# A change to a kernel

A Trainium2 kernel in raw Bass. Each change is traced through the code before it is run; then its result is given, and at the end why.

## The inputs

From the reference program:

~~~python
kernel_name = 'mk_xattn_seq_d2_seqx_r8_8b004c'
~~~

The reference program's inputs, by name, type and shape:

~~~text
x: float32 [4, 256, 160]
ctx_2048: float32 [4, 1601, 256]
fside_Bx4x4_0: float32 [4, 4, 4]
fside_S_0: float32 [256]
L0_xattn_w_q: float32 [160, 160]
L0_xattn_w_k: float32 [256, 160]
L0_xattn_w_v: float32 [256, 160]
L0_xattn_w_k_ip: float32 [256, 160]
L0_xattn_w_v_ip: float32 [256, 160]
L0_xattn_w_out: float32 [160, 160]
L0_xattn_b_out: float32 [160]
L1_xattn_W_q: float32 [160, 160]
L1_xattn_W_k: float32 [256, 160]
L1_xattn_W_v: float32 [256, 160]
L1_xattn_W_k_ip: float32 [256, 160]
L1_xattn_W_v_ip: float32 [256, 160]
L1_xattn_W_out: float32 [160, 160]
L1_xattn_b_out: float32 [160]
~~~

## The kernel

This version passes the check below. Parts that the changes do not touch are left out, as marked.

~~~python
from contextlib import ExitStack
import numpy as np
import concourse.bass as bass
from concourse import mybir
F32 = mybir.dt.float32
BF16 = mybir.dt.bfloat16
F16 = mybir.dt.float16
U32 = mybir.dt.uint32
ALU = mybir.AluOpType
ACT = mybir.ActivationFunctionType
AX = mybir.AxisListType
P = 128
B, S, D, C = 4, 256, 160, 256
H, DH = 20, 8
TOK = 1601
IP = (8, 4)
TXT = (TOK - IP[0], TOK - IP[1])
NT = (TOK + P - 1) // P
NPAD = NT * P
NK = 1600
PAIRS = H // 2
G = B * PAIRS
NH = S // P
U = B * NH
VW = (9, 13)
AT = 14
XW = AT + C + AT
RING = 4
KROWS = 96
Q_PART = (0, 0, 0, 1, 1, 2)
K_RUNS = ((0, 3), (3, 2), (5, 1))
SCALE = float(DH) ** -0.5
# ... lines 33 to 36 left out
KSEG = ((0, 0, 128, 0, 0), (1, 0, 32, 0, 16), (1, 32, 96, 1, 0), (2, 0, 64, 1, 12))
def build(nc, x, ctx_in, bbox, spatial, w, consts, out):
    top = ExitStack()
    with top:
        def sbuf(name, shape, dt, stack=top):
            return stack.enter_context(nc.sbuf_tensor(name, shape, dt))
        KS = [nc.dram_tensor(f"k_parts_{l}", [H, B, 3, DH, NK], BF16).ap() for l in range(2)]
        QS = [nc.dram_tensor(f"q_parts_{l}", [H, 6, DH, B, S], BF16).ap() for l in range(2)]
        VS = [nc.dram_tensor("v_cols_0", [PAIRS, B, P, NT, 2 * VW[0]], F32).ap(),
              nc.dram_tensor("v_cols_1", [PAIRS, B, P, 2 * NT * 2 * VW[1]], F16).ap()]
        ps_x = top.enter_context(nc.psum_tensor("ps_x", [P, 2, 512], F32))
        ps_y = top.enter_context(nc.psum_tensor("ps_y", [P, 2, 512], F32))
        ps_t = top.enter_context(nc.psum_tensor("ps_t", [P, 2, 512], F32))
        ps_v = top.enter_context(nc.psum_tensor("ps_v", [P, 512], F32))
        ps_n = top.enter_context(nc.psum_tensor("ps_n", [P, 512], F32))
        banks = [ps_x[:, 0], ps_x[:, 1], ps_y[:, 0], ps_y[:, 1], ps_t[:, 0], ps_t[:, 1], ps_v[:, :], ps_n[:, :]]
        K = dict(
            ident=sbuf("ident", [P, P], F32), identb=sbuf("identb", [P, P], BF16), fold=sbuf("fold", [P, 2 * VW[0]], F32),
            xq=sbuf("xq", [P, U, D], F32),
            ipT=sbuf("ipT", [P, 2, B, IP[0]], F32),
            eh=sbuf("eh", [P, B, NT, XW], F16), el=sbuf("el", [P, B, NT, XW], F16),
            inv=sbuf("inv", [P, 3, B], F32),
            res=sbuf("res", [P, G * NH * 2 * VW[1]], F32),
            n2=sbuf("n2", [P, G, 4], F32),
            kb=sbuf("kb", [P, RING, NPAD], BF16),
            qb=sbuf("qb", [P, RING, 2 * S], BF16),
        )
        for layer in range(2):
            with ExitStack() as st:
# ... lines 66 to 71 stand in the diff
                    sc=sbuf(f"sc_{layer}", [P, U, H * n], F32, st),
                    base=sbuf(f"base_{layer}", [P, U, D], F32, st),
                )
                if not layer:
                    L.update(mask=sbuf("mask", [P, U, 1, n], F32, st), vaug=sbuf("vaug", [P, PAIRS, NT, 2, VW[0]], F32, st),
                             vcut=sbuf("vcut", [P, PAIRS, 2, NT, 2, VW[1]], F16, st),
                             v1_sent=st.enter_context(nc.semaphore("v1_sent")), v_sent=st.enter_context(nc.semaphore("v_sent")))
# ... lines 79 to 88 stand in the diff
    W = H * IP[layer]
    return ((0, min(P, W)),) + (((P, W),) if W > P else ())
CHUNK_AT = ({0: (1, 3), 2: (1, 4), 3: (1, 5), 5: (1, 6), 7: (1, 7), 8: (2, 0), 10: (2, 1), 11: (2, 2)},
            {0: (1, 1), 2: (1, 2), 3: (1, 3), 5: (1, 4), 6: (1, 5), 8: (1, 6), 9: (1, 7), 11: (2, 0)})
# ... lines 93 to 101 stand in the diff
        def sem(name):
            return st.enter_context(nc.semaphore(name))
        LAST = TOK - P * (NT - 1)
        TR, KI, KC = (NT + 1) // 2, 12, 400
        ctxT = sbuf("ctxT", [P, 2, NPAD], F32)
        kp = sbuf("kp", [P, 3, 3, NK], BF16)
        vaug, vcut, v_sent = L["vaug"], L["vcut"], L["v_sent"]
# ... lines 109 to 118 left out
        weights_in, init = sem("weights_in"), sem("init")
        pool_init = sem("pool_init")
        filled = [sem(f"filled_{n}") for n in range(8)]
        freed = [sem(f"freed_{n}") for n in range(8)]
        ip_done, k0_done, k1_done, k2_done = sem("ip_done"), sem("k0_done"), sem("k1_done"), sem("k2_done")
        k_sent = sem("k_sent")
        amax_done, amax_all, bits = sem("amax_done"), sem("amax_all"), sem("bits")
        vh_done = sem("vh_done")
        centred, exp_done, sm_step = sem("centred_0"), sem("exp_done_p"), sem("sm_step")
        smax = K["res"][:, RR * KC:RR * KC + U * H]
        ssum = K["n2"][:].rearrange("p g h -> p (g h)")[:, 0:U * H]
        eh_done, el_done = sem("eh_done"), sem("el_done")
        def fills(b, n):
            return 4 * b + n // 8 + 1
        with nc.Block() as block:
            @block.sync
            def _(sp):
                def load(b):
                    src = ctx_in[b] if isinstance(b, int) else ctx_in[bass.ds(b, 1)].rearrange("a t c -> (a t) c")
                    sp.dma_start(e32[:, 0:NT - 1, :], src[0:P * (NT - 1)].rearrange("(t p) c -> p t c", p=P)).then_inc(ctx_loaded, 16)
                    sp.dma_start(e32[0:LAST, NT - 1, :], src[P * (NT - 1):TOK]).then_inc(ctx_loaded, 16)
                def send(b):
                    for m, r0, rows, l, h0 in KSEG:
                        sp.wait_ge(k2_done, KI * b + 4 * (m + 1))
                        sp.wait_ge(init, 1)
# ... lines 144 to 149 stand in the diff
                        sp.wait_ge(init, 1)
                        sp.dma_start(VS[0][:, bass.ds(b, 1), :, t0:t1].rearrange("g b p t n -> p b g (t n)"),
                                     vaug[:, :, t0:t1].rearrange("p g t i n -> p g (t i n)")).then_inc(v_sent, 16)
                    if not isinstance(b, int) or b < B - 1:
                        send_cut_v(sp, VS, L, b)
                for l in range(2):
                    sp.dma_start(wk[:, :, l * D:(l + 1) * D], w["wk"][l].rearrange("(c p) n -> p c n", p=P)).then_inc(weights_in, 16)
                    sp.dma_start(wv[:, :, l * D:(l + 1) * D], w["wv"][l].rearrange("(c p) n -> p c n", p=P)).then_inc(weights_in, 16)
                def turn(b):
                    sp.wait_ge(el_done, 2 * b)
                    sp.wait_ge(freed[TR - 1], fills(b - 1, TR - 1))
                    sp.wait_ge(init, 1)
                    load(b)
                    send(b - 1)
                turn(1)
# ... lines 165 to 171 stand in the diff
                    def bank(n):
                        if n >= 8 or not first:
                            pe.wait_ge(freed[n % 8], fills(b, n) - 1)
                        return banks[n % 8]
                    pe.wait_ge(ctx_loaded, 32 * (b + 1))
                    for n in range(TR):
                        ps = bank(n)
                        for t in range(2 * n, min(2 * n + 2, NT)):
                            for c in range(2):
                                at = ((t % 2) * 2 + c) * P
                                last = pe.transpose(ps[:, at:at + P], e32[:, t, c * P:(c + 1) * P], K["ident"][:])
# ... lines 183 to 207 left out
            def copy_transposed(eng, copy, b, n):
                nt = 2 if n < TR - 1 else 1
                eng.wait_ge(filled[n], fills(b, n))
                src = banks[n][:, 0:nt * 2 * P].rearrange("p (t c q) -> p c t q", t=nt, c=2)
                dst = ctxT[:, :, 2 * n * P:(2 * n + nt) * P].rearrange("p c (t q) -> p c t q", t=nt)
                copy(dst, src).then_inc(freed[n], 1)
            def context_part(part, rows, b, t0, t1):
                if isinstance(b, int):
                    return part[0:rows, b, t0:t1, AT:AT + C]
                return part[0:rows, bass.ds(b, 1), t0:t1, AT:AT + C].rearrange("p b t c -> p (b t) c")
            def v_pieces(n, t, rows):
                dots = banks[n % 8][0:rows, 2 * D:2 * D + IP[1]].unsqueeze(1).unsqueeze(1).to_broadcast([rows, PAIRS, 2, IP[1]])
                return ((1, [vcut[0:rows, :, c, t, :, 0:DH] for c in range(2)],
                         banks[n % 8][0:rows, D:2 * D].rearrange("p (g i d) -> p g i d", g=PAIRS, i=2)),
                        (2, [vcut[0:rows, :, c, t, :, DH + 1:VW[1]] for c in range(2)], dots))
            @block.scalar
            def _(act):
                def batch(b, first):
                    for n in range(TR) if first else (1, 3, 4, 5):
                        copy_transposed(act, nc.scalar.copy, b, n)
                    if first:
                        act.wait_ge(centred, 1)
                        nc.scalar.activation(L["sc"][:], L["sc"][:], ACT.Exp).then_inc(exp_done, 1)
                    if not first:
                        act.wait_ge(k_sent, 16 * 3 * len(KSEG) * b)
                    for n in range(KI):
# ... lines 234 to 237 left out
                        if n == 3:
# ... lines 239 to 241 left out
                            for t0, t1, rows in ((0, NT - 1, P), (NT - 1, NT, TXT[1] - P * (NT - 1))):
                                nc.scalar.activation(context_part(K["eh"], rows, b, t0, t1), e32[0:rows, t0:t1, :], ACT.Copy,
                                                     scale=scale[0:rows]).then_inc(eh_done, 1)
                    act.wait_ge(pool_init, 4)
                    if not first:
                        act.wait_ge(v_sent, 16 * 2 * b)
                        act.wait_ge(L["v1_sent"], 16 * b)
                    for t in range(NT):
                        n = TR + KI + t
                        act.wait_ge(filled[n % 8], fills(b, n))
                        rows = min(P, TXT[0] - t * P)
                        nc.scalar.copy(vaug[0:rows, :, t, :, 0:DH], banks[n % 8][0:rows, 0:D].rearrange("p (g i d) -> p g i d", g=PAIRS, i=2))
                        rows = min(P, TXT[1] - t * P)
                        for which, dst, src in v_pieces(n, t, rows):
                            last = nc.scalar.activation(dst[0], src, ACT.Copy, scale=scales[0:rows, which:which + 1].bitcast(F32))
# ... lines 257 to 261 left out
            def _(pool):
                nc.gpsimd.memset(vaug[:], 0.0)
                nc.gpsimd.memset(vcut[:], 0.0).then_inc(pool_init, 1)
                pool.wait_ge(pool_init, 1)
                for l, ones in ((0, vaug[:, :, :, :, DH]), (1, vcut[:, :, 0, :, :, DH])):
                    rows = TXT[l] - P * (NT - 1)
                    nc.gpsimd.memset(ones[:, :, 0:NT - 1], 1.0)
                    last = nc.gpsimd.memset(ones[0:rows, :, NT - 1], 1.0)
                last.then_inc(pool_init, 3)
                pool.wait_ge(amax_done, 1)
                nc.gpsimd.partition_all_reduce(amax[:, 3:4], amax[:, 2:3], P, bass.bass_isa.ReduceOp.max).then_inc(amax_all, 1)
                def batch(b):
                    pool.wait_ge(amax_done, b + 2)
                    nc.gpsimd.partition_all_reduce(amax[:, 1:2], amax[:, 0:1], P, bass.bass_isa.ReduceOp.max).then_inc(amax_all, 1)
# ... lines 276 to 286 left out
                nc.gpsimd.memset(K["qb"][:], 0.0)
                nc.gpsimd.memset(K["kb"][:, :, TXT[0]:NPAD], 0.0).then_inc(pool_init, 1)
                pool.wait_ge(pool_init, 5)
                nc.gpsimd.memset(K["kb"][KROWS:KROWS + 2, :, 0:TXT[0]], 1.0).then_inc(pool_init, 1)
                pool.wait_ge(pool_init, 6)
# ... lines 292 to 295 left out
            def _(dve):
# ... lines 297 to 309 left out
                link(softmax(nc.vector, dve, link, L, 0, L["mask"], None, smax, ssum, centred, exp_done))
                def batch(b, first):
                    for n in () if first else (0, 2, 6):
                        copy_transposed(dve, nc.vector.tensor_copy, b, n)
                    if not first:
                        dve.wait_ge(filled[7], fills(b, 31) - 4)
                    tok = slice(IP[0] - IP[1], IP[0])
                    ip = K["ipT"][:, :, b, tok] if isinstance(b, int) else K["ipT"][:, :, bass.ds(b, 1), tok].rearrange("p c b n -> p c (b n)")
                    nc.vector.tensor_copy(wv[:, :, 2 * D:2 * D + IP[1]], ip).then_inc(ip_done, 1)
                    nc.vector.tensor_reduce(amax[:, 0:1], e32[:], AX.XY, ALU.max, apply_absolute_value=True).then_inc(amax_done, 1)
                    for n in range(KI):
# ... lines 321 to 325 left out
                        if not first or n >= RR:
# ... lines 327 to 331 left out
                        if n == 1:
                            dve.wait_ge(amax_all, b + 2)
                            if not first:
                                dve.wait_ge(el_done, 2 * b)
                                dve.wait_ge(freed[7], fills(b - 1, 31))
                            if first:
# ... lines 338 to 349 left out
                            inv = K["inv"][:, :, b:b + 1] if isinstance(b, int) else K["inv"][:, :, bass.ds(b, 1)]
# ... lines 351 to 353 left out
                        if n in (5, 6):
                            t0, t1, rows = ((0, NT - 1, P), (NT - 1, NT, TXT[1] - P * (NT - 1)))[n - 5]
                            dve.wait_ge(eh_done, 2 * b + n - 4)
                            nc.vector.scalar_tensor_tensor(out=context_part(K["el"], rows, b, t0, t1), in0=e32[0:rows, t0:t1, :],
                                                           scalar=scales[0:rows, 0:1].bitcast(F32),
                                                           in1=context_part(K["eh"], rows, b, t0, t1), op0=ALU.mult, op1=ALU.subtract).then_inc(el_done, 1)
                    for t in range(NT):
                        n = TR + KI + t
                        rows = min(P, TXT[1] - t * P)
                        dve.wait_ge(vh_done, NT * b + t + 1)
                        for which, dst, src in v_pieces(n, t, rows):
                            for i in range(2):
                                last = nc.vector.scalar_tensor_tensor(out=dst[1][:, :, i], in0=src[:, :, i],
                                                                      scalar=scales[0:rows, which:which + 1].bitcast(F32),
                                                                      in1=dst[0][:, :, i], op0=ALU.mult, op1=ALU.subtract)
                        last.then_inc(freed[n % 8], 1)
# ... lines 370 to 376 stand in the diff
        def sem(name):
            return st.enter_context(nc.semaphore(f"{name}_{layer}"))
        R1 = D - P
        n = IP[layer]
        W = H * n
        CH = ((0, P), (P, D))
# ... lines 383 to 391 stand in the diff
        bias = sbuf("bias", [P, D], F32)
        mask_k = (sbuf("mask_k0", [P, W], F32), sbuf("mask_k1", [R1, W], F32))
        mask_v = tuple(sbuf(f"mask_v{i}", [b - a, D], F32) for i, (a, b) in enumerate(RC))
# ... lines 395 to 401 stand in the diff
        bv_made, bv_done, sc_made = sem("bv_made"), sem("bv_done"), sem("sc_made")
        if first:
            x, ctx_in, e32, ctx_loaded, bbox = first
            tokens = sbuf("tokens", [B * IP[0], C], F32)
            boxes = sbuf("boxes", [P, B, 4, 4], F32)
            grid = sbuf("grid", [P, 1 + NH], F32)
            cond = sbuf("cond", [P, 4, B, 4], F32)
            inside = sbuf("inside", [P, B, 4], F32)
            covered = sbuf("covered", [P, B], F32)
            boxes_in, dve_step, zeroed = sem("boxes_in"), sem("mask_step"), sem("zeroed")
            first_in, ip_turned, ip_out = sem("first_in"), sem("ip_turned"), sem("ip_out")
        NLOAD = 7 + len(RC)
# ... lines 414 to 430 stand in the diff
                load(wvi[:], w["wv_ip"][layer].rearrange("(c p) n -> p c n", p=P))
                load(mask_k[0][:], consts[f"mask_k{layer}"][0:P])
                load(mask_k[1][:], consts[f"mask_k{layer}"][P:D])
                for i, (a, b) in enumerate(RC):
                    load(mask_v[i][:], consts[f"mask_v{layer}"][a:b])
                load(L["wo"][0][:], w["wo"][layer][0:P])
                load(L["wo"][1][:], w["wo"][layer][P:D])
                load(bias[:], w["bo"][layer].partition_broadcast(P))
                if first:
                    src = ctx_in[0, 0:P * (NT - 1)].rearrange("(t p) c -> p t c", p=P)
                    sp.dma_start(e32[:, 0:NT - 1, :], src).then_inc(ctx_loaded, 16)
                    sp.wait_ge(zeroed, 1)
                    sp.dma_start(e32[0:TOK - P * (NT - 1), NT - 1, :], ctx_in[0, P * (NT - 1):TOK, :]).then_inc(ctx_loaded, 16)
                for m in range(2):
                    sp.wait_ge(cut[m], 4)
                    h0, nh = ((0, P // DH), (P // DH, R1 // DH))[m]
# ... lines 447 to 452 stand in the diff
                    pe.wait_ge(first_in, 16 * (4 + B))
                    for c in range(2):
                        last = pe.transpose(banks[7][:, c * B * IP[0]:(c + 1) * B * IP[0]], tokens[:, c * P:(c + 1) * P],
                                            K["ident"][0:B * IP[0], 0:B * IP[0]])
                    last.then_inc(ip_turned, 1)
                for u in range(U):
                    pe.transpose(banks[u // 4][:, (u % 4) * P:(u % 4 + 1) * P], K["xq"][:, u, 0:P], K["ident"][:])
# ... lines 460 to 465 stand in the diff
                for m, (c0, c1) in enumerate(CH):
                    for h in range(2):
                        ps = banks[4 + 2 * m + h][0:c1 - c0, :]
                        pe.matmul(ps, w0[:, c0:c1], xT0[:, h * 512:(h + 1) * 512], start=True, stop=False)
                        pe.matmul(ps, w1[:, c0:c1], xT1[:, h * 512:(h + 1) * 512], start=False, stop=True).then_inc(made, 1)
                pe.wait_ge(loaded, 16 * NLOAD)
                for i, (a, b) in enumerate(CH):
# ... lines 473 to 478 left out
                for b in range(B):
                    for i, (r0, r1) in enumerate(RC):
                        for c in range(2):
                            last = pe.matmul(banks[2 + b][0:r1 - r0, i * D:(i + 1) * D], ip_rep[:, c, b, r0:r1], wvi[:, c, :],
# ... lines 483 to 487 left out
                for u in range(U):
# ... lines 489 to 493 left out
            def _(act):
                if first:
# ... lines 496 to 498 left out
                for h in range(2):
                    nc.scalar.copy(xT0[:, h * 512:(h + 1) * 512], banks[h]).then_inc(xT_done, 1)
                for m in range(2):
                    for h in range(2):
                        act.wait_ge(made, 2 * m + h + 1)
                        nc.scalar.copy(qT[m][:, h * 512:(h + 1) * 512], banks[4 + 2 * m + h][0:(P, R1)[m], :]).then_inc(q_done, 1)
                act.wait_ge(kip_made, 1)
                for i, (a, b) in enumerate(CH):
                    nc.scalar.copy(kip[i][:].rearrange("p b n -> p (b n)"), banks[i][0:b - a, 0:B * n]).then_inc(kip_out, 1)
                for u in range(U):
                    act.wait_ge(sc_made, u + 1)
# ... lines 510 to 515 stand in the diff
                nc.gpsimd.tensor_tensor(L["base"][:], K["xq"][:], bias[:].unsqueeze(1).to_broadcast([P, U, D]), ALU.add)
            def cut_parts(eng, m, q):
                steps = cut[m]
                eng.tensor_copy(parts[m][:, 0], q).then_inc(steps, 1)
                eng.wait_ge(steps, 1)
                eng.tensor_tensor(r[m][:], q, parts[m][:, 0], ALU.subtract).then_inc(steps, 1)
                eng.wait_ge(steps, 2)
                eng.tensor_copy(parts[m][:, 1], r[m][:]).then_inc(steps, 1)
                eng.wait_ge(steps, 3)
                eng.tensor_tensor(parts[m][:, 2], r[m][:], parts[m][:, 1], ALU.subtract).then_inc(steps, 1)
            @block.vector
            def _(dve):
                vec = nc.vector
                if first:
# ... lines 530 to 534 left out
                    vec.memset(e32[64:P, NT - 1, :], 0.0).then_inc(zeroed, 1)
                    dve.wait_ge(boxes_in, 32)
                    for h in range(NH):
                        for c, (coord, at, op) in enumerate(((0, 0, ALU.is_le), (1, 1 + h, ALU.is_le), (2, 0, ALU.is_ge), (3, 1 + h, ALU.is_ge))):
                            last = vec.tensor_scalar(cond[:, c], boxes[:, :, :, coord], grid[:, at:at + 1], None, op)
                        link(last)
                        link(vec.tensor_tensor(cond[:, 0:2], cond[:, 0:2], cond[:, 2:4], ALU.mult))
                        link(vec.tensor_tensor(inside[:], cond[:, 0], cond[:, 1], ALU.mult))
                        vec.tensor_scalar(L["mask"][:, h:U:NH, 0, 4:8], inside[:], -NEG, NEG, ALU.mult, ALU.add)
                        link(vec.tensor_reduce(covered[:], inside[:], AX.X, ALU.max))
# ... lines 545 to 551 stand in the diff
                    last = vec.tensor_copy(ip_rep[:, c].rearrange("p b (h n) -> p b h n", n=n),
                                           K["ipT"][:, c, :, tok].unsqueeze(2).to_broadcast([P, B, H, n]))
                last.then_inc(rep_done, 1)
                dve.wait_ge(q_done, 2)
                cut_parts(vec, 0, qT[0][:])
                dve.wait_ge(loaded, 16 * NLOAD)
                dve.wait_ge(kip_out, 2)
                for i in range(2):
                    rows = CH[i][1] - CH[i][0]
                    vec.tensor_tensor(bk[i][:], kip[i][:].unsqueeze(2).to_broadcast([rows, B, H, n]),
                                      mask_k[i][:].rearrange("p (h n) -> p h n", n=n).unsqueeze(1).to_broadcast([rows, B, H, n]),
                                      ALU.mult).then_inc(bk_done, 1)
                for b in range(B):
                    dve.wait_ge(bv_made, b + 1)
                    for i, (r0, r1) in enumerate(RC):
                        last = vec.tensor_tensor(L["bv"][i][:, b, :], banks[2 + b][0:r1 - r0, i * D:(i + 1) * D], mask_v[i][:], ALU.mult)
                    last.then_inc(bv_done, 1)
                dve.wait_ge(q_done, 4)
                cut_parts(vec, 1, qT[1][:])
def attend(nc, K, L, layer, KS, QS, VSs, ps_x, ps_y, ps_t, ps_v, ps_n):
    with ExitStack() as st:
        def sbuf(name, shape, dt):
            return st.enter_context(nc.sbuf_tensor(f"{name}_{layer}", shape, dt))
        def sem(name):
            return st.enter_context(nc.semaphore(f"{name}_{layer}"))
        VS = VSs[layer]
        NV = TXT[layer]
        CUT = ((NV + 1) // 2, NV // 2)
        kb, qb = K["kb"], K["qb"]
        cols = VW[layer]
        vb = sbuf("vb", [P, 2, 1 + layer, NT, 2, cols], F16 if layer else F32)
        pe32 = sbuf("pe32", [P, 2 - layer, NT, 2 * S], F32)
        if layer:
            ph = sbuf("ph", [P, 2, NT, 2 * S], F16)
            pl = sbuf("pl", [P, 2, NT, 2 * S], F16)
            junk = sbuf("junk", [P, 2, S], F32)
        else:
            acc = sbuf("acc", [P, 2, S], F32)
        mx = sbuf("mx", [P, 2, 8], F32)
        mm = sbuf("mm", [P, 2, 4], F32)
        mn = sbuf("mn", [P, 2, 4], F32)
# ... lines 593 to 599 stand in the diff
        m_turned, m_rows = sem("m_turned"), sem("m_rows")
        st_made, exp_done = sem("st_made"), sem("exp_done")
        if layer:
            half_done, low_done, norm_made, norm_out = sem("half_done"), sem("low_done"), sem("norm_made"), sem("norm_out")
            v_placed = sem("v_placed")
        else:
            acc_made, acc_out, turned, turned_out = sem("acc_made"), sem("acc_out"), sem("turned"), sem("turned_out")
# ... lines 607 to 615 left out
        def at_least(eng, semaphore, value):
            if not isinstance(value, int) or value > 0:
                eng.wait_ge(semaphore, value)
# ... lines 619 to 625 left out
                    step(k, o)
            for s in range(G - 2, G + 2):
                step(0, s)
        def has(k, o, d):
            return not isinstance(k, int) or 0 <= o + d < G
        with nc.Block() as block:
            @block.sync
# ... lines 633 to 652 stand in the diff
                        sp.wait_ge(v_placed if layer else acc_made, s - 1)
# ... lines 654 to 661 stand in the diff
                    sp.wait_ge(L["v_sent"], 16 * 2 * B)
                    send_cut_v(sp, VSs, L, B - 1)
                with sp.Fori(1, G // 4, 1) as k:
                    for o in range(4):
                        load_v(k, o - 3)
                        load(k, o)
                for s in range(G - 3, G):
                    load_v(0, s)
                if not layer:
                    sp.wait_ge(L["v1_sent"], 16 * B)
            @block.tensor
            def _(pe):
                pe.wait_ge(ready, 2)
                def scores(k, o, c):
                    if not has(k, o, 1):
                        return
                    s, n = 4 * k + o + 1, (o + 1) % RING
                    hh, e = c // 2, c % 2
                    if c == 0:
                        pe.wait_ge(kq_loaded[n], 128 * uses(k, o + 1, RING))
                    at_least(pe, chunk_max, 8 * s + c - 1)
                    ps = (ps_x, ps_y)[c % 2]
                    k0, k1 = (0, CUT[0]) if e == 0 else (CUT[0], NV)
                    for a in range(k0, k1, 512):
                        z = min(a + 512, k1)
                        last = pe.matmul(ps[:, (a - k0) // 512, 0:z - a], qb[0:KROWS, n, hh * P:(hh + 1) * P],
                                         kb[0:KROWS, n, a:z], start=True, stop=True)
# ... lines 689 to 705 left out
                def turn_result(k, o):
# ... lines 707 to 710 left out
                    pe.wait_ge(m_rows, min(s + 1, G) if isinstance(s, int) else s + 1)
# ... lines 712 to 715 left out
                def exponents(k, o, t):
                    if not has(k, o, 0):
                        return
                    s, n = 4 * k + o, o % RING
# ... lines 720 to 723 left out
                    pe.matmul(tile_bank(o, t), kb[0:KROWS + 2, n, t * P:(t + 1) * P], qb[0:KROWS + 2, n, :],
                              start=True, stop=True).then_inc(st_made, 1)
                def products(k, o, tiles):
# ... lines 727 to 733 left out
                    for i in range(2):
                        for t in tiles:
                            r0 = 32 * (2 * i + t % 2)
                            last = pe.matmul(ps_v[r0:r0 + cols, 0:S], vb[:, n, 0, t, i, :], pe32[:, n, t, i * S:(i + 1) * S],
# ... lines 738 to 775 left out
            def _(act):
                def step(k, o):
                    s = 4 * k + o
                    def unit_out(d, hh):
# ... lines 780 to 787 left out
                        dst = dst[:, g:g + 1] if isinstance(g, int) else dst[:, bass.ds(g, 1)]
                        if not isinstance(g, int) or g >= 2:
                            act.wait_ge(norm_out, g - 1)
                        nc.scalar.activation(junk[:, hh % 2, :], ps[:, c0:c0 + C], ACT.Square, accum_out=dst)
                        dst = result_of(K, 1)[:, s + d, h, i, :] if isinstance(s, int) else \
                            result_of(K, 1)[:, bass.ds(s + d, 1), h, i, :].rearrange("p g v -> p (g v)")
                        nc.scalar.copy(dst, ps[:, v0:v0 + cols]).then_inc(norm_out, 1)
                    unit_out(-2, 3)
                    if has(k, o, -2) and not layer:
                        act.wait_ge(acc_made, s - 1)
                        nc.scalar.copy(acc[:, o % 2, :], ps_v[:, 0:S]).then_inc(acc_out, 1)
                    for t in range(NT):
                        if t in (4, 7, 10):
                            unit_out(-1, t // 3 - 1)
                        if t == MAX_AT and has(k, o, 1):
                            act.wait_ge(m_turned, s + 2)
                            nc.scalar.copy(qb[KROWS:KROWS + 2, (o + 1) % RING, :], maxima_bank(o)).then_inc(m_rows, 1)
                        if has(k, o, 0):
                            if t == 0 and (not isinstance(s, int) or s >= 2):
# ... lines 807 to 810 left out
                            act.wait_ge(st_made, NT * s + t + 1)
                            if layer and t % 2 == 0 and (not isinstance(s, int) or s >= 1):
# ... lines 813 to 818 left out
                        if t == 6 and not layer and has(k, o, -2):
                            act.wait_ge(turned, s - 1)
                            dst = result_of(K, 0).rearrange("p g h i v -> p g h (i v)")
                            dst = dst[:, s - 2] if isinstance(s, int) else dst[:, bass.ds(s - 2, 1)].rearrange("p g h n -> p (g h) n")
                            src = ps_n[:, 0:32 * NH].rearrange("p (h n) -> p h n", h=NH)[:, :, 0:2 * cols]
                            nc.scalar.copy(dst, src).then_inc(turned_out, 1)
                steps(act, step)
            @block.gpsimd
            def _(pool):
                nc.gpsimd.memset(shift[:], SHIFT[layer]).then_inc(ready, 1)
                pool.wait_ge(ready, 2)
                def step(k, o):
# ... lines 831 to 835 left out
                    if not isinstance(s, int) or s >= 2:
# ... lines 837 to 843 left out
            def _(dve):
                if layer:
                    nc.vector.memset(kb[KROWS:KROWS + 2, :, TXT[0]:NV], 1.0)
                nc.vector.memset(ps_v[:], 0.0).then_inc(ready, 1)
                def step(k, o):
                    s = 4 * k + o
                    def chunk(d, c):
# ... lines 851 to 853 left out
                        if c == 0 and (not isinstance(s, int) or pair >= 2):
# ... lines 855 to 857 left out
                        src = (ps_x, ps_y)[c % 2][:].rearrange("p a b -> p (a b)")[:, 0:w]
                        nc.vector.tensor_reduce(mx[:, (o + d) % 2, c:c + 1], src, AX.X, ALU.max).then_inc(chunk_max, 1)
                        if c == 7:
                            dve.wait_ge(chunk_max, 8 * (pair + 1))
                            if not isinstance(s, int) or pair >= 1:
# ... lines 863 to 886 left out
def softmax(vec, dve, link, L, layer, extra, spat, smax, ssum, centred, exp_done):
    n = IP[layer]
    sc = L["sc"]
    if layer:
        link(vec.tensor_tensor(sc[:], sc[:], extra[:].rearrange("p u h n -> p u (h n)"), ALU.add))
    else:
        for u in range(U):
            last = vec.tensor_tensor(sc[:, u].rearrange("p (h n) -> p h n", n=n), sc[:, u].rearrange("p (h n) -> p h n", n=n),
# ... lines 895 to 897 left out
    link(vec.tensor_reduce(smax[:], flat, AX.X, ALU.max))
    vec.tensor_tensor(flat, flat, smax[:].unsqueeze(2).to_broadcast([P, U * H, n]), ALU.subtract).then_inc(centred, 1)
    dve.wait_ge(exp_done, 1)
    link(vec.tensor_reduce(ssum[:], flat, AX.X, ALU.add))
    link(vec.reciprocal(ssum[:], ssum[:]))
    if layer:
        s4 = ssum[:].rearrange("p (b h k) -> p b h k", b=B, h=NH)
        link(vec.tensor_tensor(s4, s4, spat[:].unsqueeze(1).unsqueeze(3).to_broadcast([P, B, NH, H]), ALU.mult))
    return vec.tensor_tensor(flat, flat, ssum[:].unsqueeze(2).to_broadcast([P, U * H, n]), ALU.mult)
def close(nc, K, L, layer, banks, consts, spatial, out):
    with ExitStack() as st:
        def sbuf(name, shape, dt):
            return st.enter_context(nc.sbuf_tensor(f"{name}_{layer}", shape, dt))
        def sem(name):
            return st.enter_context(nc.semaphore(f"{name}_{layer}"))
# ... lines 913 to 916 left out
        sc, bv = L["sc"], L["bv"]
        pT = tuple(sbuf(f"pT{i}", [b - a, U, P], F32) for i, (a, b) in enumerate(RC))
        rz = sbuf("rz", [P, G, NH, 2], F32)
        text = sbuf("text", [P, U, D], F32)
        both = sbuf("both", [P, U, D], F32)
        oT = (sbuf("oT0", [P, U, P], F32), sbuf("oT1", [D - P, U, P], F32))
        dve_step = sem("dve_step")
        pT_made, pT_out0, o_made, o_out = sem("pT_made"), sem("pT_out0"), sem("o_made"), sem("o_out")
        pT_out1 = sem("pT_out1") if len(RC) > 1 else None
        oT_made, oT_out0, oT_out1 = sem("oT_made"), sem("oT_out0"), sem("oT_out1")
        y_made, y_out = sem("y_made"), sem("y_out")
        if layer:
            NLOAD = NH + 1
            shapes_in, stored = sem("shapes_in"), sem("stored")
            root_done, sq_done, sq_made = sem("root_done"), sem("sq_done"), sem("sq_made")
            centred, exp_done, prob_done = sem("centred"), sem("exp_done"), sem("prob_done")
            extra = sbuf("extra", [P, U, H, n], F32)
            smax, ssum = sbuf("smax", [P, U * H], F32), sbuf("ssum", [P, U * H], F32)
# ... lines 935 to 940 left out
        with nc.Block() as block:
            if layer:
                @block.sync
                def _(sp):
                    for h in range(NH):
                        sp.dma_start(spat[:, h:h + 1], spatial[h * P:(h + 1) * P].rearrange("(p o) -> p o", o=1)).then_inc(shapes_in, 16)
                    sp.dma_start(ones[:], consts["ones"]).then_inc(shapes_in, 16)
                    for u in range(U):
# ... lines 949 to 951 left out
                    sp.wait_ge(stored, 16 * U)
            @block.tensor
            def _(pe):
# ... lines 955 to 962 left out
                for u in range(U):
                    for i, (r0, r1) in enumerate(RC):
                        last = pe.transpose(banks[u][0:r1 - r0, i * P:(i + 1) * P], sc[:, u, r0:r1], K["ident"][:])
                    last.then_inc(pT_made, 1)
                for u in range(U):
# ... lines 968 to 973 left out
                for u in range(U):
# ... lines 975 to 978 left out
                for u in range(U):
                    pe.wait_ge(oT_out0, u + 1)
                    pe.wait_ge(oT_out1, u + 1)
                    for i in range(2):
                        last = pe.matmul(banks[u][:, 0:D], oT[i][:, u, :], L["wo"][i][:], start=(i == 0), stop=(i == 1))
                    last.then_inc(y_made, 1)
            @block.scalar
            def _(act):
# ... lines 987 to 992 left out
                for u in range(U):
# ... lines 994 to 997 left out
                for u in range(U):
# ... lines 999 to 1002 left out
            def _(dve):
# ... lines 1004 to 1008 left out
                vec = nc.vector
                res = result_of(K, layer)
                sums = res.rearrange("p g h i v -> p (g h) i v")[:, :, :, DH]
                if layer:
                    vec.tensor_tensor(sq[:], K["ipT"][:, :, :, tok], K["ipT"][:, :, :, tok], ALU.mult).then_inc(sq_done, 1)
                    dve.wait_ge(shapes_in, 16 * NLOAD)
                    dve.wait_ge(root_done, 2)
                    link(vec.tensor_scalar(ipn[:], ipn[:], EPS, None, ALU.max))
                    link(vec.reciprocal(ipn[:], ipn[:]))
                    for b in range(B):
                        last = vec.tensor_scalar(ipn[:, b], ipn[:, b], K["inv"][:, 2, b:b + 1], SEM_SCALE, ALU.mult, ALU.mult)
                    link(last)
                    for b in range(B):
                        for h in range(NH):
                            g = slice(b, G, B)
                            last = vec.tensor_scalar(norm[:, g, h, :], root[:, g, h:4:NH], K["inv"][:, 0, b:b + 1], None, ALU.mult)
                    link(last)
                    link(vec.scalar_tensor_tensor(out=norm[:].rearrange("p g h i -> p (g h) i"), in0=sums, scalar=EPS,
                                                  in1=norm[:].rearrange("p g h i -> p (g h) i"), op0=ALU.mult, op1=ALU.max))
                    link(vec.reciprocal(norm[:], norm[:]))
                    for u in range(U):
                        b, h = u // NH, u % NH
                        g = slice(b, G, B)
                        dots = res[:, g, h, :, DH + 1:VW[1]]
                        last = vec.tensor_tensor(extra[:, u].rearrange("p (g i) n -> p g i n", i=2), dots,
                                                 norm[:, g, h, :].unsqueeze(3).to_broadcast([P, PAIRS, 2, n]), ALU.mult)
                    link(last)
                    for b in range(B):
                        e = extra[:, NH * b:NH * (b + 1)].rearrange("p u h n -> p (u h) n")
                        last = vec.tensor_tensor(e, e, ipn[:, b].unsqueeze(1).to_broadcast([P, NH * H, n]), ALU.mult)
                    link(last)
                    softmax(vec, dve, link, L, 1, extra, spat, smax, ssum, centred, exp_done).then_inc(prob_done, 1)
                link(vec.reciprocal(rz[:].rearrange("p g h i -> p (g h) i"), sums))
                if layer:
                    for b in range(B):
                        last = vec.tensor_scalar(rz[:, b:G:B], rz[:, b:G:B], K["inv"][:, 1, b:b + 1], None, ALU.mult)
                    link(last)
                for u in range(U):
                    b, h = u // NH, u % NH
                    g = slice(b, G, B)
                    last = vec.tensor_tensor(text[:, u].rearrange("p (g i d) -> p g i d", i=2, d=DH), res[:, g, h, :, 0:DH],
                                             rz[:, g, h, :].unsqueeze(3).to_broadcast([P, PAIRS, 2, DH]), ALU.mult)
                link(last)
                for u in range(U):
                    dve.wait_ge(o_made, u + 1)
                    vec.tensor_tensor(both[:, u, :], banks[u][:, 0:D], text[:, u, :], ALU.add).then_inc(o_out, 1)
                for u in range(U):
                    dve.wait_ge(y_made, u + 1)
                    vec.tensor_tensor(K["xq"][:, u, :], banks[u][:, 0:D], L["base"][:, u, :], ALU.add).then_inc(y_out, 1)
def kernel(**inputs):
# ... lines 1059 to 1063 left out
    def give(name, a):
        a = np.ascontiguousarray(a)
        arrays[f"in_{name}"] = a
        aps[name] = nc.dram_tensor(f"in_{name}", a.shape, mybir.dt.from_np(a.dtype), kind="ExternalInput").ap()
# ... lines 1068 to 1075 left out
    at = np.arange(S)
    gx, gy = (at % side).astype(f) / f(side - 1), (at // side).astype(f) / f(side - 1)
    grid = np.stack([gx[0:P], gy[0:P], gy[P:S]], axis=1)
# ... lines 1079 to 1082 left out
    for l in range(2):
        row, col = np.arange(D)[:, None] // DH, np.arange(H * IP[l])[None] // IP[l]
        give(f"c_mask_k{l}", (row == col).astype(f))
        give(f"c_mask_v{l}", (row == col).astype(f).T)
    out = nc.dram_tensor("out_0", (B, S, D), F32, kind="ExternalOutput").ap()
    consts = {k[2:]: v for k, v in aps.items() if k.startswith("c_")}
    a = lambda names: [aps[names[0]], aps[names[1]]]
    w = dict(
        wq=a(("L0_xattn_w_q", "L1_xattn_W_q")), wk=a(("L0_xattn_w_k", "L1_xattn_W_k")),
# ... lines 1092 to 1095 left out
    build(nc, aps["x"], aps["ctx_2048"], aps["fside_Bx4x4_0"], aps["fside_S_0"], w, consts, out)
    r = run_bass_kernel_spmd(nc, [arrays], core_ids=[0])
    return r.results[0]["out_0"]
~~~

## The check

Each version is built for the chip and then run in the instruction-level simulator with its race detector on. The run must end, and the outputs must be finite and agree with the reference within bounds. A version can fail by a data race, a semaphore race, a deadlock, NaN or inf, wrong values, a read of memory that it has not written, or a refusal by the build. The simulator fills memory that was never written with NaN and refuses most reads of bytes that still belong to an earlier tile. The race detector takes semaphore waits and drains, with what follows from them, as order. Queue order serves between TensorE's matmuls and transposes, except in the row-tile case below; on another engine it does not order a compute instruction's write after an earlier compute instruction's read, whatever the distance. It also counts as data races, when nothing orders them, two engines on one PSUM bank and 32-partition quadrant, reads included; two matmuls from different row tiles of one tiling mode into one bank and quadrant; and two Pool instructions in which different Q7 cores both read or both write the same 16 partitions, the cores being counted from each operand's start partition. A wait on an engine's compute instruction covers its earlier compute instructions. Most reads of SBUF or PSUM bytes last written under another tensor's name are refused, padding included.

## Change 1, to the kernel above

~~~diff
--- before.py
+++ after.py
@@ -66,6 +66,7 @@
                 n = IP[layer]
                 L = dict(
                     parts=(sbuf(f"qp0_{layer}", [P, 3, U * P], BF16, st), sbuf(f"qp1_{layer}", [D - P, 3, U * P], BF16, st)),
+                    kq_loaded=[st.enter_context(nc.semaphore(f"kq_loaded_{m}_{layer}")) for m in range(RING)],
                     sent=[st.enter_context(nc.semaphore(f"sent_{m}_{layer}")) for m in range(2)],
                     wo=(sbuf(f"wo0_{layer}", [P, D], F32, st), sbuf(f"wo1_{layer}", [D - P, D], F32, st)),
                     bv=tuple(sbuf(f"bv{i}_{layer}", [b - a, B, D], F32, st) for i, (a, b) in enumerate(token_rows(layer))),
@@ -79,10 +80,10 @@
                     with ExitStack() as first:
                         e32 = sbuf("e32", [P, NT, C], F32, first)
                         ctx_loaded = first.enter_context(nc.semaphore("ctx_loaded"))
-                        queries(nc, K, L, 0, banks, w, consts, QS[0], (x, ctx_in, e32, ctx_loaded, bbox))
-                        prepare(nc, K, L, banks, ctx_in, w, e32, ctx_loaded, KS, VS)
+                        queries(nc, K, L, 0, banks, w, consts, KS[0], QS[0], (x, ctx_in, e32, ctx_loaded, bbox))
+                        prepare(nc, K, L, banks, ctx_in, w, e32, ctx_loaded, KS, QS, VS)
                 else:
-                    queries(nc, K, L, 1, banks, w, consts, QS[1], None)
+                    queries(nc, K, L, 1, banks, w, consts, KS[1], QS[1], None)
                 attend(nc, K, L, layer, KS[layer], QS[layer], VS, ps_x, ps_y, ps_t, ps_v, ps_n)
                 close(nc, K, L, layer, banks, consts, spatial, out if layer else None)
 def token_rows(layer):
@@ -93,9 +94,22 @@
 PRODUCTS_AT = {1: (0, 1), 2: (2, 3), 4: (4, 5), 7: (6, 7), 9: (8, 9), 10: (10, 11), 12: (12,)}
 def send_cut_v(sp, VS, L, b):
     sp.dma_start(VS[1][:, bass.ds(b, 1)].rearrange("g b p n -> p b g n"), L["vcut"][:].rearrange("p g c t i n -> p g (c t i n)")).then_inc(L["v1_sent"], 16)
+def load_pair(sp, K, L, layer, KS, QS, k, o, first=False):
+    n = o % RING
+    loaded = L["kq_loaded"][n]
+    for i in range(2):
+        for j, parts in K_RUNS:
+            src = KS[bass.ds(2 * (k + o // B) + i, 1), o % B, 0:parts, :, 0:TXT[layer]].rearrange("h j d k -> (h j d) k")
+            r0 = 48 * i + DH * j
+            sp.dma_start(K["kb"][r0:r0 + DH * parts, n, 0:TXT[layer]], src).then_inc(loaded, 16)
+    if first:
+        sp.wait_ge(L["sent"][0], 16 * 6)
+    for i in range(2):
+        src = QS[bass.ds(2 * (k + o // B) + i, 1), :, :, o % B, :].rearrange("h j d q -> (h j d) q")
+        sp.dma_start(K["qb"][48 * i:48 * i + 48, n, i * S:(i + 1) * S], src).then_inc(loaded, 16)
 def result_of(K, layer):
     return K["res"][:, 0:G * NH * 2 * VW[layer]].rearrange("p (g h i v) -> p g h i v", g=G, h=NH, i=2)
-def prepare(nc, K, L, banks, ctx_in, w, e32, ctx_loaded, KS, VS):
+def prepare(nc, K, L, banks, ctx_in, w, e32, ctx_loaded, KS, QS, VS):
     with ExitStack() as st:
         def sbuf(name, shape, dt):
             return st.enter_context(nc.sbuf_tensor(name, shape, dt))
@@ -144,6 +158,10 @@
                         for part in range(3):
                             dst = KS[l][h0:h0 + rows // DH, bass.ds(b, 1), part]
                             sp.dma_start(dst, kp[r0:r0 + rows, m, part, :]).then_inc(k_sent, 16)
+                    if isinstance(b, int) and b == B - 1:
+                        sp.wait_ge(k_sent, 16 * 3 * len(KSEG) * B)
+                        sp.wait_ge(pool_init, 6)
+                        load_pair(sp, K, L, 0, KS[0], QS[0], 0, 0, first=True)
                     for t0, t1 in ((0, NT // 2), (NT // 2, NT)):
                         n = TR + KI + t1 - 1
                         sp.wait_ge(freed[n % 8], fills(b, n))
@@ -165,7 +183,6 @@
                 with sp.Fori(2, B, 1) as b:
                     turn(b)
                 send(B - 1)
-                sp.wait_ge(k_sent, 16 * 3 * len(KSEG) * B)
             @block.tensor
             def _(pe):
                 def batch(b, first):
@@ -370,7 +387,7 @@
                 batch(0, True)
                 with dve.Fori(1, B, 1) as b:
                     batch(b, False)
-def queries(nc, K, L, layer, banks, w, consts, QS, first):
+def queries(nc, K, L, layer, banks, w, consts, KS, QS, first):
     with ExitStack() as st:
         def sbuf(name, shape, dt):
             return st.enter_context(nc.sbuf_tensor(f"{name}_{layer}", shape, dt))
@@ -383,9 +400,9 @@
         RC = token_rows(layer)
         tok = slice(IP[0] - n, IP[0])
         wq = w["wq"][layer]
-        xT0, xT1 = sbuf("xT0", [P, U * P], F32), sbuf("xT1", [R1, U * P], F32)
+        xT0, xT1 = sbuf("xT0", [P, U * P], F32), sbuf("xT1", [P, U * P], F32)
         qT = (sbuf("qT0", [P, U * P], F32), sbuf("qT1", [R1, U * P], F32))
-        w0, w1 = sbuf("wq0", [P, D], F32), sbuf("wq1", [R1, D], F32)
+        w0, w1 = sbuf("wq0", [P, D], F32), sbuf("wq1", [P, D], F32)
         parts = L["parts"]
         r = (sbuf("qr0", [P, U * P], F32), sbuf("qr1", [R1, U * P], F32))
         wki, wvi = sbuf("wki", [P, 2, D], F32), sbuf("wvi", [P, 2, D], F32)
@@ -395,7 +412,7 @@
         ip_rep = sbuf("ip_rep", [P, 2, B, W], F32)
         kip = (sbuf("kip0", [P, B, n], F32), sbuf("kip1", [R1, B, n], F32))
         bk = (sbuf("bk0", [P, B, H, n], F32), sbuf("bk1", [R1, B, H, n], F32))
-        w_in, loaded = sem("w_in"), sem("loaded")
+        w_in, loaded, padded = sem("w_in"), sem("loaded"), sem("padded")
         turned, xT_done, made, q_done = sem("turned"), sem("xT_done"), sem("made"), sem("q_done")
         cut = (sem("cut_0"), sem("cut_1"))
         rep_done, kip_made, kip_out, bk_done = sem("rep_done"), sem("kip_made"), sem("kip_out"), sem("bk_done")
@@ -414,17 +431,21 @@
         with nc.Block() as block:
             @block.sync
             def _(sp):
+                def load_wq():
+                    sp.dma_start(w0[:], wq[0:P]).then_inc(w_in, 16)
+                    sp.dma_start(w1[0:R1], wq[P:D]).then_inc(w_in, 16)
+                if not first:
+                    load_wq()
                 if first:
                     sp.dma_start(boxes[:].rearrange("p b m c -> p (b m c)"), bbox.rearrange("b m c -> (b m c)").partition_broadcast(P)).then_inc(boxes_in, 16)
                     sp.dma_start(grid[:], consts["grid"]).then_inc(boxes_in, 16)
                     sp.dma_start(K["ident"][:], consts["ident"]).then_inc(first_in, 16)
                     for h in range(2):
                         sp.dma_start(K["xq"][:, h * NH * 2:(h + 1) * NH * 2], x[2 * h:2 * h + 2].rearrange("b (h p) c -> p (b h) c", p=P)).then_inc(first_in, 16)
+                    load_wq()
                     sp.dma_start(K["fold"][:], consts["fold"]).then_inc(first_in, 16)
                     for b in range(B):
                         sp.dma_start(tokens[b * IP[0]:(b + 1) * IP[0], :], ctx_in[b, TOK - IP[0]:TOK, :]).then_inc(first_in, 16)
-                sp.dma_start(w0[:], wq[0:P]).then_inc(w_in, 16)
-                sp.dma_start(w1[:], wq[P:D]).then_inc(w_in, 16)
                 def load(dst, src):
                     sp.dma_start(dst, src).then_inc(loaded, 16)
                 load(wki[:], w["wk_ip"][layer].rearrange("(c p) n -> p c n", p=P))
@@ -447,6 +468,8 @@
                     for j, part in enumerate(Q_PART):
                         dst = QS[h0:h0 + nh, j].rearrange("h d b q -> h d (b q)")
                         sp.dma_start(dst, parts[m][:, part, :]).then_inc(L["sent"][m], 16)
+                    if layer and m == 0:
+                        load_pair(sp, K, L, layer, KS, QS, 0, 0, first=True)
             @block.tensor
             def _(pe):
                 if first:
@@ -460,6 +483,7 @@
                     last = pe.transpose(banks[2 + u // 4][0:R1, (u % 4) * P:(u % 4 + 1) * P], K["xq"][:, u, P:D], K["ident"][:])
                 last.then_inc(turned, 1)
                 pe.wait_ge(w_in, 32)
+                pe.wait_ge(padded, 2 * (P // R1 - 1))
                 pe.wait_ge(xT_done, 4)
                 if first:
                     pe.wait_ge(ip_out, 1)
@@ -510,6 +534,10 @@
                     nc.scalar.activation(L["sc"][:, u], banks[u][:, 0:W], ACT.Copy, scale=SCALE)
             @block.gpsimd
             def _(pool):
+                for r0 in range(R1, P, R1):
+                    nc.gpsimd.memset(xT1[r0:r0 + R1, :], 0.0).then_inc(padded, 1)
+                    nc.gpsimd.memset(w1[r0:r0 + R1, :], 0.0).then_inc(padded, 1)
+                pool.wait_ge(padded, 2 * (P // R1 - 1))
                 pool.wait_ge(loaded, 16 * NLOAD)
                 if first:
                     pool.wait_ge(first_in, 16 * (4 + B))
@@ -545,7 +573,7 @@
                         link(vec.tensor_scalar(L["mask"][:, h:U:NH, 0, 0:4], covered[:].unsqueeze(2).to_broadcast([P, B, 4]), NEG, None, ALU.mult))
                 dve.wait_ge(turned, 1)
                 for h in range(2):
-                    vec.tensor_copy(xT1[:, h * 512:(h + 1) * 512], banks[2 + h][0:R1, :]).then_inc(xT_done, 1)
+                    vec.tensor_copy(xT1[0:R1, h * 512:(h + 1) * 512], banks[2 + h][0:R1, :]).then_inc(xT_done, 1)
                 if first:
                     dve.wait_ge(ip_out, 1)
                 for c in range(2):
@@ -593,7 +621,7 @@
         shift = sbuf("shift", [P, 4], F32)
         mp = sbuf("mp", [P, 2, 4, 2], BF16)
         ready = sem("ready")
-        kq_loaded = [sem(f"kq_loaded_{n}") for n in range(RING)]
+        kq_loaded = L["kq_loaded"]
         v_loaded = [sem(f"v_loaded_{n}") for n in range(2)]
         chunk_made, chunk_max = sem("chunk_made"), sem("chunk_max")
         m1, m2, m3, m_parts = sem("m1"), sem("m2"), sem("m3"), sem("m_parts")
@@ -633,20 +661,10 @@
             def _(sp):
                 sp.wait_ge(ready, 2)
                 def load(k, o):
-                    s, n = 4 * k + o, o % RING
-                    if not isinstance(s, int) or s >= RING:
-                        sp.wait_ge(st_made, NT * (s - RING + 1))
-                        sp.wait_ge(ready, 2)
-                    for i in range(2):
-                        for j, parts in K_RUNS:
-                            src = KS[bass.ds(2 * (k + o // B) + i, 1), o % B, 0:parts, :, 0:NV].rearrange("h j d k -> (h j d) k")
-                            r0 = 48 * i + DH * j
-                            sp.dma_start(kb[r0:r0 + DH * parts, n, 0:NV], src).then_inc(kq_loaded[n], 16)
-                    if isinstance(s, int) and s == 0:
-                        sp.wait_ge(L["sent"][0], 16 * 6)
-                    for i in range(2):
-                        src = QS[bass.ds(2 * (k + o // B) + i, 1), :, :, o % B, :].rearrange("h j d q -> (h j d) q")
-                        sp.dma_start(qb[48 * i:48 * i + 48, n, i * S:(i + 1) * S], src).then_inc(kq_loaded[n], 16)
+                    s = 4 * k + o
+                    sp.wait_ge(st_made, NT * (s - RING + 1))
+                    sp.wait_ge(ready, 2)
+                    load_pair(sp, K, L, layer, KS, QS, k, o)
                 def load_v(k, o):
                     s = 4 * k + o
                     if not isinstance(s, int) or s >= 2:
@@ -654,8 +672,8 @@
                         sp.wait_ge(ready, 2)
                     src = VS[bass.ds(k + o // B, 1), o % B].rearrange("g p n -> (g p) n" if layer else "g p t n -> (g p) (t n)")
                     sp.dma_start(vb[:, o % 2].rearrange("p c t i n -> p (c t i n)"), src).then_inc(v_loaded[o % 2], 16)
-                for s in range(RING):
-                    load(0, s)
+                for s in range(1, RING):
+                    load_pair(sp, K, L, layer, KS, QS, 0, s)
                 load_v(0, 0)
                 sp.wait_ge(L["sent"][1], 16 * 6)
                 if not layer:
~~~

### Trace

1. The diff, in order.
- `L` gains `kq_loaded`, four semaphores per layer.
- `queries` and `prepare` gain `KS` / `QS` arguments.
- New `load_pair` writes `kb` rows 0:96 and `qb` rows 0:96 of slot `o % RING`.
- In `prepare`, `send` gains, for an integer `b == B - 1`, waits on `k_sent` and `pool_init` plus a first `load_pair`. The closing `k_sent` wait is removed.
- In `queries`, `xT1` and `w1` grow from 32 to 128 rows, and semaphore `padded` is added. The `wq` loads move earlier, layer 1 gets an early `load_pair`, PE waits on `padded`, Pool clears the new rows, and the DVE copy is narrowed to `xT1[0:R1]`.
- In `attend`, `kq_loaded` comes from `L`, `load` keeps only its steady form, and the opening loop starts at 1.

2. Counts in `load_pair`. `K_RUNS` has 3 entries, times 2 heads, gives 6 DMAs; the queries add 2. Eight DMAs of 16 give 128. PE waits `kq_loaded[n], 128 * uses(k, o + 1, RING)`, so slot 0 first needs 128 and gets exactly that from the early load. Slots 1, 2 and 3 come from `for s in range(1, RING)`. Pairs 4 to 39 come from `Fori(1, G // 4, 1)` with G = 40, so k = 1..9 and o = 0..3. No pair is loaded twice or missed.

3. Slot reuse. For s = 4, `load` waits `st_made >= 13 * 1`. PE has then finished all 13 exponent matmuls of pair 0 and long passed its wait for 128, so new increments on `kq_loaded[0]` cannot meet that wait. For s = 20 the wait is 13 * 17 = 221, and for s = 39 it is 13 * 36 = 468. The condition `s >= RING` that was dropped was always true for these calls.

4. Does the early load in layer 0 read `KS[0]` before it is written? `send(b)` issues 4 segments times 3 parts, 12 DMAs per batch. The wait is `16 * 3 * len(KSEG) * B` = 768, which is 12 * 16 * 4. It stands after the KSEG loop of the last batch. `turn(1)` sends batch 0 and the `Fori(2, B)` turns send 1 and 2 with a non-integer or smaller `b`. The final `send(B - 1)` has `b` = 3, an int. All 48 DMAs have been issued when the wait is reached, and only the full count satisfies it. The Trainium skill's DMA page says the full increment means the data has landed. The removed closing wait is therefore replaced by an equal one, which also covers `KS[1]` for layer 1.

5. Does it read `QS[0]` too soon? Pair 0 at o = 0 takes heads 0 and 1. `m` = 0 writes heads 0..15 in 6 DMAs on `sent[0]`, and `first=True` waits `16 * 6` = 96 before the query loads. Heads 16..19 ride on `sent[1]`, which `attend` still awaits with `sp.wait_ge(L["sent"][1], 16 * 6)` before the later pairs in the loop. Pairs 1 to 3 still have k = 0 and heads 0 and 1, under the earlier `sent[0]` wait in SP's own order.

6. Can Pool's fills destroy the early load? Pool clears all of `qb`, then `kb[:, :, 1593:1664]` with an increment to 5, then writes ones at `kb[96:98, :, 0:1593]` with an increment to 6. The increments are 1, 3, 1, 1, totalling 6. SP waits `pool_init >= 6`. The `qb` memset carries no increment, but a wait on a Pool compute instruction covers Pool's earlier compute instructions. The loads touch `kb` rows 0:96, columns 0:1593, and `qb` rows 0:96, all ordered. Lines 276 to 286 and 292 to 295 are left out; no printed line uses `kb` or `qb` as scratch in `prepare`.

7. Could the added waits close a cycle? While SP sits at `pool_init >= 6`, the V sends of batch 3 have not been issued. Within `prepare`, ACT's printed wait for V sends is `v_sent, 16 * 2 * b`, which for b = 3 needs 96 from batches 0 to 2. Those sends precede the last `send`. `v1_sent, 16 * b` needs 48, from the sends of batches 0, 1 and 2, also issued earlier. PE waits `ctx_loaded` 32 * 4 for the last batch, issued by the last `turn`. In the printed lines DVE waits on banks and `vh_done`, not on SP. Pool's printed waits are `amax_done` only. The printed lines form no cycle.

8. The load may still be running when the block of `prepare` ends. `kb`, `qb` and `kq_loaded` belong to `K` and `L`, not to the inner stack, so none of them is released. The load reads DRAM only, so the released `kp`, `ctxT` and `e32` are not involved, and `kp`'s readers finished at 768.

9. Writers beside slot 0 in `attend`: DVE writes `kb[96:98, :, 1593:1597]` in layer 1, and ACT writes `qb[96:98]`. The load covers rows below 96 only, so losing the `ready` wait for slot 0 exposes nothing. PE keeps its own `pe.wait_ge(ready, 2)`.

10. Layer 1: is the early load ordered after layer 0's reads of slot 0? SP reaches it after `cut[0] >= 4`. That comes from DVE after `q_done`, which follows `made`, from PE matmuls later on PE's queue than every layer 0 use of `kb` and `qb`. The order holds through semaphores even without regard to block ends. The load covers columns 0:1597, leaving the zero padding beyond. `sent[0]` is waited inside at 96, and all six DMAs were just issued. SP goes on to `cut[1]`, which needs `loaded` in full, and every `load` stands earlier.

11. Padding: R1 = 32, so `range(32, 128, 32)` gives 32, 64, 96. Two memsets each make 6 increments, and `2 * (P // R1 - 1)` = 6. The starts are quadrant boundaries. Does the K = 128 matmul read unwritten bytes? `w1` rows 0:32 come by DMA (`w_in` 32 from two loads), the rest by Pool (`padded` 6). `xT1` rows 0:32 come from the DVE copies, the rest by Pool, all columns. PE waits `w_in`, `padded` and `xT_done` 4 before the matmuls. Zero times zero adds nothing, so values stay. DVE and DMA rows are disjoint from Pool's rows.

12. Space and legality: a 32-row SBUF tensor already reserves its bytes on all 128 partitions, so the wider tensors cost nothing. Contraction 128 with output rows 128 or 32 and N = 512 fits one bank. GpSimd touches only SBUF here. The four semaphores merely move from `attend` to `L`; names `kq_loaded_{m}_{layer}` stay unique, since `attend` no longer makes them.

13. The moved `load_wq` increments `w_in` only. `first_in` still totals ident 1, xq 2, fold 1, tokens 4, that is 8 * 16, matching `16 * (4 + B)`. In layer 1 `w0` and `w1` are written at block start, after the previous block's users; the removed neighbours carried no wait that protected them.

14. Weighing: the riskiest new access is the load of `kb` and `qb` slot 0 inside `prepare`, closed by `sp.wait_ge(k_sent, ...)` at 768, `sp.wait_ge(pool_init, 6)` and the `sent[0]` wait at 96. The residual risk lies in the Pool lines left out. The forecast is that the version passes.

Verdict before the run: it passes the check (chance of passing: 88 in 100).

### Result

The version passed the check.

## Why change 1 passed

A near version failed with a data race:

~~~text
RaceCondition: Serialization hazard (Pool instruction with Q7 core 0 writing SBUF partitions 32-47 then Pool instruction with Q7 core 2 writing SBUF partitions 32-47): the earlier instruction is Pool instruction #6 and engine Pool is only synchronized with Pool instructions through #4 when the current instruction issues; two Q7 cores both reading, or both writing, the same 16 SBUF partitions at the same time can corrupt data and hang the Pool engine (seen on trn2 hardware). Make the Pool engine wait for the earlier instruction's completion before it issues the current one.
Earlier instruction:
[cut]
~~~

From that version to this one (the hunks that bear on the fault; 5 others are left out):

~~~diff
--- before.py
+++ after.py
@@ -539,4 +538,5 @@
                     nc.gpsimd.memset(xT1[r0:r0 + R1, :], 0.0).then_inc(padded, 1)
                     nc.gpsimd.memset(w1[r0:r0 + R1, :], 0.0).then_inc(padded, 1)
+                pool.wait_ge(padded, 2 * (P // R1 - 1))
                 pool.wait_ge(loaded, 16 * NLOAD)
                 if first:
~~~

The weak place is the Pool queue in `queries`. The six new memsets start at partitions 32, 64 and 96. Each operand's Q7 cores are counted from its own start, so the memset of `w1[r0:r0 + R1, :]` or `xT1[r0:r0 + R1, :]` with `r0` = 32 has core 0 writing partitions 32-47. The next printed Pool compute instruction writes `L["base"][:]` over all 128 partitions from 0, so its core 2 writes 32-47. `pool.wait_ge(loaded, 16 * NLOAD)` counts DMAs and does not order the memsets.

`pool.wait_ge(padded, 2 * (P // R1 - 1))` does: it waits for 6, and exactly 2 × 3 increments exist. The near version lacks this line on Pool, and its message reports core 0 and then core 2 writing 32-47, with Pool synchronized only through #4 when the earlier instruction is #6. The pair is likely a memset at 32 followed by the `base` add, since the message does not name the tensors. PE's own wait on `padded` does not order Pool.

The deciding rule comes from the check and the message: two Pool instructions in which different cores write the same 16 partitions, with nothing else to order them, need a completion wait or an explicit drain between them. The early load of layer 0 is held by `k_sent` at 768, `pool_init` at 6 and `sent[0]` at 96; that of layer 1 comes after `cut[0]` at 4 and waits `sent[0]` at 96 before its query loads.

On a chip. No chip run of this version is shown, and a pass in the simulator leaves that open.

The trace in hindsight. The forecast was right. Steps 4 to 6 soundly closed the early load. Step 11 counted the 6 `padded` increments and closed PE's reads. No step examined Pool against Pool: the added `pool.wait_ge(padded, ...)` was never listed or tested, so the risk shown by the near version stayed unseen. Step 7 is false in "Pool's printed waits are `amax_done` only": Pool also waits `pool_init` at 1, 5 and 6, all met by its own increments, so no cycle follows. Its list for DVE is also short: the printed lines make DVE wait on `amax_all`, `eh_done` and `el_done` too, none of which SP increments. Steps 6 and 7 rested partly on left-out Pool lines; the pass settles that doubt for the checker.

To carry over. When memsets that start at partition 32, 64 or 96 are added on Pool, map the Q7 cores from each operand's start and check that Pool itself waits for them, or drains, before an instruction whose different cores write the same partitions. A wait that only another engine makes, or a Pool wait on DMA loads that do not depend on the memsets, does not order that pair.
